# A change to a kernel

A Trainium2 kernel in raw Bass. Each change is traced through the code before it is run; then its result is given, and at the end why.

## The inputs

From the reference program:

~~~python
kernel_name = 'mk_adj_resnorm_d4_adj_r2_b6daa0'
~~~

The reference program's inputs, by name, type and shape:

~~~text
x: float32 [32, 256, 384]
adj: bool [32, 256, 256]
L0_gnn_W: float32 [12, 384, 32]
L0_gnn_b: float32 [32]
L0_gnn_w_src: float32 [12, 32, 1]
L0_gnn_w_dst: float32 [12, 32, 1]
L0_gnn_H_w: float32 [384, 384]
L0_gnn_H_b: float32 [384]
L1_gnn_Wq: float32 [384, 384]
L1_gnn_bq: float32 [384]
L1_gnn_Wk: float32 [384, 384]
L1_gnn_bk: float32 [384]
L1_gnn_Wv: float32 [384, 384]
L1_gnn_bv: float32 [384]
L1_gnn_Wf: float32 [384, 384]
L1_gnn_bf: float32 [384]
L2_gnn_Wq: float32 [384, 384]
L2_gnn_bq: float32 [384]
L2_gnn_Wk: float32 [384, 384]
L2_gnn_bk: float32 [384]
L2_gnn_Wv: float32 [384, 384]
L2_gnn_bv: float32 [384]
L2_gnn_Wf: float32 [384, 384]
L2_gnn_bf: float32 [384]
L3_gnn_Wq: float32 [384, 384]
L3_gnn_bq: float32 [384]
L3_gnn_Wk: float32 [384, 384]
L3_gnn_bk: float32 [384]
L3_gnn_Wv: float32 [384, 384]
L3_gnn_bv: float32 [384]
L3_gnn_Wf: float32 [384, 384]
L3_gnn_bf: float32 [384]
~~~

## The kernel

This version passes the check below. Parts that the changes do not touch are left out, as marked.

~~~python
import concourse.bass as bass
from concourse import mybir
from contextlib import ExitStack
F32 = mybir.dt.float32
F32R = mybir.dt.float32r
BF16 = mybir.dt.bfloat16
U8 = mybir.dt.uint8
ALU = mybir.AluOpType
ACT = mybir.ActivationFunctionType
P = 128
B, N, D = 32, 256, 384
NT = N // P
DC = D // P
# ... lines 14 to 16 left out
HEADS, HEAD_DIM = 6, 64
# ... lines 18 to 21 left out
START = 4
def at(per_unit, half, u, n):
    return half * (2 * per_unit) + (u * per_unit + n + START)
def start(eng, *sems):
    for s in sems:
        eng.sem_inc(s, START)
def f32(ap):
    return ap.bitcast(F32)
def every_slot(eng, first, slot):
    last = first + (HALVES - 1)
# ... lines 32 to 34 left out
        half = first + pair
# ... lines 36 to 42 left out
def held(eng, sem, value, passed):
    eng.wait_ge(sem, value)
# ... lines 45 to 49 left out
def gat_phase(nc, x, adj, y, w, w_sd, b_row, hb_rows, ident_dram, sel_dram, fold_dram):
    STEPS = 9
    GROUPS = GAT_HEADS // 2
    with ExitStack() as ctx:
        def sb(name, shape, dt=F32):
            return ctx.enter_context(nc.sbuf_tensor("g_" + name, shape, dt))
        def sem(name):
            return ctx.enter_context(nc.semaphore("g_" + name))
        x_sb = [sb(f"x{p}", [P, NT, D]) for p in range(2)]
# ... lines 59 to 89 left out
        residual = [sb(f"residual{p}", [P, NT, D]) for p in range(2)]
# ... lines 91 to 98 left out
        cx_ps = [ctx.enter_context(nc.psum_tensor(f"g_cx{i}", [P, 512], F32)) for i in range(2)]
        pj_ps = [ctx.enter_context(nc.psum_tensor(f"g_pj{i}", [P, 512], F32)) for i in range(2)]
        passed = sem("passed")
        x_loaded = [sem(f"x_loaded{p}") for p in range(2)]
        stored = [sem(f"stored{p}") for p in range(2)]
        consts_loaded = sem("consts_loaded")
        consts_ready, zeros_ready, half_ready = sem("consts_ready"), sem("zeros_ready"), sem("half_ready")
        w_hi_done, w_split, hb_ready = sem("w_hi_done"), sem("w_split"), sem("hb_ready")
        mask_ready, x_share, x_used = sem("mask_ready"), sem("x_share"), sem("x_used")
        pj_made = sem("pj_made")
        pj_hi = sem("pj_hi")
        hi_copied = sem("hi_copied")
        pj_read = sem("pj_read")
        back_made, back_read = sem("back_made"), sem("back_read")
        scores, lrelu, maxed = sem("scores"), sem("lrelu"), sem("maxed")
        exped, inverted = sem("exped"), sem("inverted")
        transposed, pt_hi_done, pt_split = sem("transposed"), sem("pt_hi_done"), sem("pt_split")
        contexts, ctx_read, ctx_bias, ctx_min, ctx_exp, elu_done = (
            sem("contexts"), sem("ctx_read"), sem("ctx_bias"), sem("ctx_min"), sem("ctx_exp"), sem("elu_done"))
        gate_done = sem("gate_done")
        gated, summed, bn, aggr = sem("gated"), sem("summed"), sem("bn"), sem("aggr")
        var_eps, rstd_done, ln_done = sem("var_eps"), sem("rstd_done"), sem("ln_done")
        X, H, TT, G, SD, LAST = 0, 2, 4, 6, 7, 8
        ALL = tuple(range(DC))
        PE_PLAN = {0: [(X, ALL)], 1: [], 2: [(X + 1, ALL)], 3: [(H, (0, 1))], 4: [(H, (2,))], 5: [(H + 1, (0, 1))], 6: [(H + 1, (2,))],
                   7: [(TT, ALL)], 8: [(TT + 1, ALL), (G, (0,))], 9: [(G, (1, 2))], 10: [(SD, ALL)], 11: [(LAST, ALL)]}
        PLAN = {j: k for j, made in PE_PLAN.items() for k, chunks in made if DC - 1 in chunks}
        BACK_PLAN = {4: 0, 5: 1}
        BANK = {X: 0, X + 1: 1, H: 0, H + 1: 0, TT: 1, TT + 1: 0, G: 1, SD: 0, LAST: 1}
        HI_STEPS = {H: 1, H + 1: 2, SD: 3}
# ... lines 129 to 131 left out
        def step(half, u, k):
            return at(STEPS, half, u, k)
# ... lines 134 to 140 left out
        def _(sp):
            def load(half, u):
                s = half * 2 + u
                sp.dma_start(x_sb[u][:, :, :], x[bass.ds(s, 1), :, :].rearrange("o (t p) d -> p (o t) d", p=P)).then_inc(x_loaded[u], 16)
                sp.dma_start(adj_sb[u][:, :, :], adj[bass.ds(s, 1), :, :].rearrange("o (t p) d -> p (o t) d", p=P)).then_inc(x_loaded[u], 16)
            def store(half, u):
                held(sp, ln_done, at(NT, half, u, NT), passed)
                sp.dma_start(y[bass.ds(half * 2 + u, 1), :, :].rearrange("o (t p) d -> p (o t) d", p=P), out_sb[u][:, :, :]).then_inc(stored[u], 16)
            start(sp, *stored)
            load(0, 0)
            for tile, source in ((ident, ident_dram), (sel, sel_dram), (fold, fold_dram), (w_stage, w), (sd_stage, w_sd), (hb_stage, hb_rows)):
                sp.dma_start(tile[:], source).then_inc(consts_loaded, 16)
            sp.dma_start(b_sb[:, :], b_row.partition_broadcast(P)).then_inc(consts_loaded, 16)
# ... lines 154 to 168 left out
            for u in range(2):
                sp.wait_ge(stored[u], 16 * HALVES + START)
        @block.gpsimd
        def _(pool):
# ... lines 173 to 176 left out
            def make_mask(half, u, prev):
                if prev:
                    pool.wait_ge(scores, at(GAT_HEADS, *prev, GAT_HEADS))
                held(pool, x_loaded[u], half * 32 + 32, passed)
                pool.tensor_scalar(mask[u][:, :, :], adj_sb[u][:, :, :], -1.0, -MASKED_GAT, ALU.add, ALU.mult).then_inc(mask_ready, 1)
            def inverse_std(half, u, eps):
                held(pool, aggr, at(NT, half, u, NT), passed)
                pool.tensor_scalar(var[:, :], mv[:, :, 1], eps, None, ALU.add).then_inc(var_eps, 1)
# ... lines 185 to 191 left out
            def total(half, u):
                held(pool, gated, at(1, half, u, 1), passed)
                pool.tensor_tensor(mix[:, :, :], mix[:, :, :], residual[u][:, :, :], ALU.add).then_inc(summed, 1)
            def share_of_x(half, u):
                pool.wait_ge(summed, at(1, half, u, -1))
                held(pool, gate_done, at(NT, half, u, NT), passed)
                pool.tensor_scalar(residual[u][:, :, :], gate[u][:, :, :], -1.0, 3.0, ALU.mult, ALU.add).then_inc(x_share, 1)
                pool.wait_ge(x_share, at(1, half, u, 1))
                pool.tensor_tensor(residual[u][:, :, :], residual[u][:, :, :], x_sb[u][:, :, :], ALU.mult).then_inc(x_used, 1)
            def layer_norm(half, u):
                pool.wait_ge(stored[u], half * 16 + START)
                held(pool, rstd_done, at(1, half, u, 1), passed)
                for t in range(NT):
                    pool.tensor_scalar(out_sb[u][:, t, :], mix[:, t, :], mv[:, t, 0:1], rstd[:, t:t + 1], ALU.subtract, ALU.mult).then_inc(ln_done, 1)
# ... lines 206 to 225 left out
        def _(act):
            start(act, pj_hi, lrelu, exped, pt_hi_done, ctx_read, ctx_exp, gate_done)
            act.wait_ge(consts_loaded, 7 * 16)
            for m in range(2):
                act.activation(w_hi[:, m], w_stage[:, m], ACT.Identity).then_inc(w_hi_done, 1)
            act.activation(sd_hi[:, :, :], sd_stage[:, :, :], ACT.Identity).then_inc(w_hi_done, 1)
            act.activation(hb_hi[:, :], hb_stage[:, :], ACT.Identity).then_inc(w_hi_done, 1)
            act.wait_ge(w_hi_done, 4)
            act.activation(hb[0:32, :], hb_hi[0:32, :], ACT.Identity)
            act.activation(ones[:, :], hb_stage[:, 0:P], ACT.Identity, scale=0.0, bias=1.0).then_inc(hb_ready, 1)
            act.wait_ge(zeros_ready, 2)
            def hi_of_step(half, u, k, prev):
                ps = pj_bank(k)
                act.wait_ge(pj_made, step(half, u, k) + 1)
                if k == SD:
                    act.activation(sd[u][:, :], ps[:, 0:N], ACT.Identity).then_inc(pj_hi, 1)
# ... lines 242 to 249 left out
                last.then_inc(pj_hi, 1)
            def gate_tanh(half, u, k):
# ... lines 252 to 254 left out
                act.wait_ge(pj_made, step(half, u, k) + 1)
                act.activation(gate[u][:, t, :], pj_bank(k)[:, 0:D], ACT.Tanh, scale=0.5).then_inc(gate_done, 1)
            def slot(cur, nxt, prev):
                for j in range(GAT_HEADS):
                    if cur:
                        act.wait_ge(scores, at(GAT_HEADS, *cur, j + 1))
                        act.wait_ge(exped, at(GAT_HEADS, *cur, j - 2))
                        act.activation(v_sb[:, j % 3], z_ps[j % 2][:, :, :], ACT.Relu, scale=-0.8).then_inc(lrelu, 1)
                    if head := behind(cur, prev, GAT_HEADS, j, 1):
                        half, u, h = head
                        act.wait_ge(maxed, at(GAT_HEADS, half, u, h + 1))
                        act.wait_ge(transposed, at(GAT_HEADS, half, u, h - 3))
                        for t in range(NT):
                            last = act.activation(exps[:, h % 4, t, :], v_sb[:, h % 3, t, :], ACT.Exp, scale=-1.0,
                                                  bias=nmax[:, u, h, t:t + 1], accum_out=sums[:, u, h, t:t + 1])
                        last.then_inc(exped, 1)
                    if nxt and PLAN.get(j) in HI_STEPS:
                        hi_of_step(*nxt, PLAN[j], prev)
                    if head := behind(cur, prev, GAT_HEADS, j, T_LAG):
# ... lines 274 to 276 left out
                        act.activation(pt_hi[:, h % 3], pt_ps[h % 2][:, :, :], ACT.Identity).then_inc(pt_hi_done, 1)
                    head = behind(cur, prev, GAT_HEADS, j, C_LAG)
                    if head and head[2] % 2 == 1:
# ... lines 280 to 282 left out
                        act.activation(ct[u][:, c, :], cx_ps[c % 2][:, 0:N], ACT.Identity).then_inc(ctx_read, 1)
# ... lines 284 to 286 left out
                    if nxt and PLAN.get(j) in (G, LAST):
                        gate_tanh(*nxt, PLAN[j])
            every_slot(act, 0, slot)
        @block.vector
        def _(dve):
            start(dve, pj_read, hi_copied, back_read, maxed, inverted, pt_split, ctx_min, elu_done, gated, bn, aggr)
# ... lines 293 to 295 left out
            dve.tensor_copy(sel_src[:, :, :], sel[:, 1, :].unsqueeze(2).to_broadcast([P, GAT_HEADS, N])).then_inc(consts_ready, 1)
            for m in range(2):
                dve.wait_ge(w_hi_done, m + 1)
                dve.tensor_tensor(w_lo[:, m], w_stage[:, m], f32(w_hi[:, m]), ALU.subtract).then_inc(w_split, 1)
            dve.wait_ge(w_hi_done, 3)
            dve.tensor_tensor(sd_lo[:, :, :], sd_stage[:, :, :], f32(sd_hi[:, :, :]), ALU.subtract).then_inc(w_split, 1)
            dve.wait_ge(w_hi_done, 4)
            dve.tensor_tensor(hb[32:64, :], hb_stage[32:64, :], f32(hb_hi[32:64, :]), ALU.subtract).then_inc(w_split, 1)
            def lo_of_step(half, u, k):
                ps = pj_bank(k)
                if k in COPY_STEPS:
                    hi, lo, first = (xt_hi, xt_lo, X) if k < H else (tt_hi, tt_lo, TT)
                    cols = slice((k - first) * P, (k - first + 1) * P)
                    src = ps[:, 0:D].rearrange("p (c n) -> p c n", c=DC)
                    dve.wait_ge(pj_made, step(half, u, k) + 1)
                    dve.tensor_copy(hi[:, :, cols], src).then_inc(hi_copied, 1)
                    dve.wait_ge(hi_copied, at(len(COPY_STEPS), half, u, COPY_STEPS[k]))
                    dve.tensor_tensor(lo[:, :, cols], src, f32(hi[:, :, cols]), ALU.subtract).then_inc(pj_read, 1)
                    return
                dve.wait_ge(pj_hi, at(len(HI_STEPS), half, u, HI_STEPS[k]))
                if k in (H, H + 1):
                    src = ps[:, 0:D].rearrange("p (c b e) -> p c b e", b=2, e=GAT_DIM)
                    for b, (hi, lo) in enumerate(parts(u, k - H)):
                        last = dve.tensor_tensor(lo, src[:, :, b, :], f32(hi), ALU.subtract)
                    last.then_inc(pj_read, 1)
                elif k == SD:
                    for q in (1, 3):
                        rows = slice(32 * q, 32 * q + 32)
                        last = dve.tensor_tensor(sd[u][rows, :], ps[rows, 0:N], f32(sd[u][rows, :]), ALU.subtract)
                    last.then_inc(pj_read, 1)
            def invert(half, u):
                dve.wait_ge(exped, at(GAT_HEADS, half, u, GAT_HEADS))
# ... lines 328 to 337 left out
            def elu_and_gate(half, u):
                dve.wait_ge(ctx_exp, at(1, half, u, 1))
                dve.scalar_tensor_tensor(cx[:, :, :], ce[:, :, :], -1.0, cx[:, :, :], ALU.add, ALU.max).then_inc(elu_done, 1)
                dve.wait_ge(elu_done, at(1, half, u, 1))
                dve.wait_ge(ln_done, at(NT, half, u, 0))
                dve.scalar_tensor_tensor(mix[:, :, :], gate[u][:, :, :], 1.0, cx[:, :, :], ALU.add, ALU.mult).then_inc(gated, 1)
# ... lines 344 to 350 left out
            def slot(cur, nxt, prev):
                for j in range(GAT_HEADS):
                    if cur:
                        held(dve, lrelu, at(GAT_HEADS, *cur, j + 1), passed)
                        for t in range(NT):
                            last = dve.tensor_tensor_reduce(
                                out=v_sb[:, j % 3, t, :], in0=z_ps[j % 2][:, t, :], in1=v_sb[:, j % 3, t, :], scale=-1.0,
                                scalar=BIG, op0=ALU.add, op1=ALU.min, accum_out=nmax[:, cur[1], j, t:t + 1])
                        last.then_inc(maxed, 1)
                    if prev and j - 1 in BACK_PLAN:
                        divide(*prev, BACK_PLAN[j - 1])
                    if prev and j == 9:
                        elu_and_gate(*prev)
                    if nxt and PLAN.get(j) in READ_STEPS:
                        lo_of_step(*nxt, PLAN[j])
                    if head := behind(cur, prev, GAT_HEADS, j, T_LAG):
                        half, u, h = head
                        dve.wait_ge(pt_hi_done, at(GAT_HEADS, half, u, h + 1))
                        dve.tensor_tensor(pt_lo[:, h % 3], pt_ps[h % 2][:, :, :], f32(pt_hi[:, h % 3]), ALU.subtract).then_inc(pt_split, 1)
# ... lines 370 to 377 left out
        def _(pe):
            start(pe, pj_made, back_made, scores, transposed, contexts)
            def make_step(half, u, k, chunks):
                ps = pj_bank(k)
                if chunks[0] == 0:
                    if k == X:
                        pe.wait_ge(pj_read, reads(half, u, SD) - len(READ_STEPS))
                    elif k == TT:
                        pe.wait_ge(back_read, at(NT, half, u, -NT))
                        pe.wait_ge(pj_hi, at(len(HI_STEPS), half, u, HI_STEPS[H + 1]))
                    elif k in (X + 1, LAST):
                        pe.wait_ge(gate_done, at(NT, half, u, 0 if k == X + 1 else 1))
                    else:
                        pe.wait_ge(pj_read, reads(half, u, {H: X, H + 1: H, TT + 1: H + 1, G: TT, SD: TT + 1}[k]))
                if k in (X, X + 1):
                    t = k - X
                    pe.wait_ge(x_loaded[u], half * 32 + 32)
                    for c in chunks:
                        last = pe.transpose(ps[:, c * P:(c + 1) * P], x_sb[u][:, t, c * P:(c + 1) * P], ident[:, :])
                elif k in (H, H + 1, G, LAST):
# ... lines 398 to 400 left out
                    for c in chunks:
                        last = product(pe, ps[:, 0:D], (xt_hi[:, c, rows], xt_lo[:, c, rows]), (w_hi[:, m, c, :], w_lo[:, m, c, :]),
                                       first=c == 0, last=m == 0 and c == DC - 1)
                    if m == 1 and DC - 1 in chunks:
                        last = pe.matmul(ps[:, 0:D], ones[:, :], hb[:, :], start=False, stop=True)
                elif k in (TT, TT + 1):
                    t = k - TT
                    for c in chunks:
                        last = pe.transpose(ps[:, c * P:(c + 1) * P], th[:, t, c * P:(c + 1) * P], ident[:, :])
                else:
                    for c in chunks:
                        last = product(pe, ps[:, 0:N], (sd_hi[:, c, :], sd_lo[:, c, :]), (tt_hi[:, c, :], tt_lo[:, c, :]),
                                       first=c == 0, last=c == DC - 1)
                if DC - 1 in chunks:
                    last.then_inc(pj_made, 1)
            def make_back(half, u, t, cur, nxt):
                if t == 0:
                    pe.wait_ge(ctx_read, at(GROUPS, half, u, GROUPS))
                    if nxt:
                        pe.wait_ge(pj_read, reads(*nxt, X + 1))
                    else:
                        pe.wait_ge(gate_done, at(NT, *(cur or (half, u)), NT))
                else:
                    pe.wait_ge(back_read, at(NT, half, u, t))
                for c in range(GROUPS):
                    last = pe.matmul(back_bank[:, c * 2 * GAT_DIM:(c + 1) * 2 * GAT_DIM], ct[u][:, c, t * P:(t + 1) * P], fold[:, :], start=True, stop=True)
                last.then_inc(back_made, 1)
            def slot(cur, nxt, prev):
                for j in range(GAT_HEADS):
                    if cur:
                        half, u = cur
                        if j == 0:
                            pe.wait_ge(pj_read, reads(half, u, SD))
                            pe.wait_ge(mask_ready, at(1, half, u, 1))
                        pe.wait_ge(maxed, at(GAT_HEADS, half, u, j - 1))
# ... lines 436 to 443 left out
                    if head := behind(cur, prev, GAT_HEADS, j, T_LAG):
                        half, u, h = head
                        pe.wait_ge(exped, at(GAT_HEADS, half, u, h + 1))
# ... lines 447 to 451 left out
                    if head := behind(cur, prev, GAT_HEADS, j, C_LAG):
# ... lines 453 to 457 left out
                        for kt in range(NT):
                            for part in (pt_lo, pt_hi):
                                last = pe.matmul(cx_ps[c % 2][:, 0:N], h_split[u][:, kt, h, :], part[:, h % 3, kt, :],
# ... lines 461 to 463 left out
                    if prev and j in BACK_PLAN:
                        make_back(*prev, BACK_PLAN[j], cur, nxt)
# ... lines 466 to 470 left out
def attention_phase(nc, y, adj, w, b_col, b_row, ident_dram):
    STEPS = 7
    Q, K, V, O = range(4)
    with ExitStack() as ctx:
        def sb(name, shape, dt=F32):
            return ctx.enter_context(nc.sbuf_tensor("a_" + name, shape, dt))
        def sem(name):
            return ctx.enter_context(nc.semaphore("a_" + name))
        x_sb = [sb(f"x{p}", [P, NT, D]) for p in range(2)]
        adj_sb = [sb(f"adj{p}", [P, NT, N], U8) for p in range(2)]
# ... lines 481 to 488 stand in the diff
        qk_hi = [sb(f"qk_hi{p}", [P, DC, 2, N], F32R) for p in range(2)]
        qk_lo = [sb(f"qk_lo{p}", [P, DC, 2, N], F32R) for p in range(2)]
        v = sb("v", [P, NT, D])
        v_hi = [sb(f"v_hi{p}", [P, NT, HEADS, P], F32R) for p in range(2)]
        v_lo = [sb(f"v_lo{p}", [P, NT, HEADS, P], F32R) for p in range(2)]
        logits = sb("logits", [P, 2, NT, N])
        probs = sb("probs", [P, 4, NT, N])
        nmax = sb("nmax", [P, 2, HEADS, NT])
        sums = sb("sums", [P, 2, HEADS, NT])
        recs = sb("recs", [P, 2, HEADS, NT])
        pt_hi, pt_lo = sb("pt_hi", [P, 2, NT, N], F32R), sb("pt_lo", [P, 2, NT, N], F32R)
        ct_hi, ct_lo = sb("ct_hi", [P, DC, N], F32R), sb("ct_lo", [P, DC, N], F32R)
        residual = [sb(f"residual{p}", [P, NT, D]) for p in range(2)]
# ... lines 502 to 507 left out
        s_ps = [ctx.enter_context(nc.psum_tensor(f"a_s{i}", [P, NT, N], F32)) for i in range(2)]
        pt_ps = [ctx.enter_context(nc.psum_tensor(f"a_pt{i}", [P, NT, N], F32)) for i in range(2)]
        cx_ps = [ctx.enter_context(nc.psum_tensor(f"a_cx{i}", [P, 512], F32)) for i in range(2)]
        pj_ps = [ctx.enter_context(nc.psum_tensor(f"a_pj{i}", [P, 512], F32)) for i in range(2)]
        passed = sem("passed")
        x_loaded = [sem(f"x_loaded{p}") for p in range(2)]
        stored = [sem(f"stored{p}") for p in range(2)]
        ident_loaded, w_loaded = sem("ident_loaded"), sem("w_loaded")
        half_ready, zeros_ready = sem("half_ready"), sem("zeros_ready")
        w_hi_done, w_split, b_ready = sem("w_hi_done"), sem("w_split"), sem("b_ready")
        mask_ready, x_biased = sem("mask_ready"), sem("x_biased")
# ... lines 519 to 524 stand in the diff
        inverted, normed = sem("inverted"), sem("normed")
        transposed, pt_hi_done, pt_split = sem("transposed"), sem("pt_hi_done"), sem("pt_split")
        contexts, ct_hi_done, ct_split = sem("contexts"), sem("ct_hi_done"), sem("ct_split")
        bn, aggr, var_eps, rstd_done, ln_done = sem("bn"), sem("aggr"), sem("var_eps"), sem("rstd_done"), sem("ln_done")
        X, C, VS = 0, 2, 5
        HI_STEPS = VS
        BACK_AT = VS
        PLAN = {0: X, 2: C + 1, 3: C + 2, 5: VS + 1}
        LATE_PLAN = {0: X + 1, 1: C, 4: VS}
        BACK_PLAN, LATE_BACK_PLAN = {4: 1}, {3: 0}
        T_LAG, C_LAG = 2, 3
        W_DMAS = 3 * 16
        def step(half, u, k):
            return at(STEPS, half, u, k)
        def pj_bank(u, k):
            return pj_ps[(u + 1 + k) % 2]
        def back_bank(u, t):
            return pj_ps[(u + 1 + BACK_AT + t) % 2]
        def head_rows(h):
            return slice((h % 2) * HEAD_DIM, (h % 2 + 1) * HEAD_DIM)
        def samples(half, u):
            return y[bass.ds(half * 2 + u, 1), :, :].rearrange("o (t p) d -> p (o t) d", p=P)
        block = ctx.enter_context(nc.Block())
        def layers(eng, begin, slot):
            with eng.Fori(0, LAYERS) as layer:
                begin(layer)
                every_slot(eng, layer * HALVES, slot)
        @block.sync
        def _(sp):
            def load(pair, u):
                sp.dma_start(x_sb[u][:, :, :], samples(pair, u)).then_inc(x_loaded[u], 16)
# ... lines 556 to 563 stand in the diff
            def load_again(half, u, pair):
                held(sp, x_biased, at(1, half, u, 1), passed)
                load(pair, u)
            def layer_samples(layer, more):
                first = layer * HALVES
                for u in range(2):
                    load_again(first, u, 1)
                with sp.Fori(0, HALVES - 2) as pair:
# ... lines 572 to 580 left out
            start(sp, *stored)
            sp.dma_start(ident[:, :], ident_dram).then_inc(ident_loaded, 16)
# ... lines 583 to 585 left out
            with sp.Fori(0, LAYERS - 1) as layer:
                held(sp, w_split, layer * 4 + 4, passed)
                held(sp, b_ready, layer + 1, passed)
                load_weights(layer + 1)
                layer_samples(layer, True)
            layer_samples(LAYERS - 1, False)
            for u in range(2):
                sp.wait_ge(stored[u], 16 * HALVES * LAYERS + START)
        @block.gpsimd
        def _(pool):
            start(pool, mask_ready, x_biased, v_split, rstd_done, var_eps, ln_done)
            pool.memset(half_neg[:, :], -0.5).then_inc(half_ready, 1)
            for p in range(2):
                pool.memset(f32(v_hi[p][:, :, :, :]), 0.0).then_inc(zeros_ready, 1)
                pool.memset(f32(v_lo[p][:, :, :, :]), 0.0).then_inc(zeros_ready, 1)
            pool.wait_ge(half_ready, 1)
            pool.wait_ge(zeros_ready, 4)
            def make_mask(half, u):
                held(pool, x_loaded[u], half * 32 + 32, passed)
                pool.tensor_scalar(mask[u][:, :, :], adj_sb[u][:, :, :], -1.0, -NEG * HEAD_DIM ** 0.5, ALU.add, ALU.mult).then_inc(mask_ready, 1)
            def add_output_bias(half, u):
# ... lines 607 to 613 stand in the diff
                src = v[:, t, :].rearrange("p (h two d) -> p h two d", two=2, d=HEAD_DIM)
                for s in range(2):
                    hi, lo = (x[u][:, t, s::2, s * HEAD_DIM:(s + 1) * HEAD_DIM] for x in (v_hi, v_lo))
                    last = pool.tensor_tensor(lo, src[:, :, s, :], f32(hi), ALU.subtract)
                last.then_inc(v_split, 1)
            def inverse_std(half, u, eps):
                held(pool, aggr, at(NT, half, u, NT), passed)
                pool.tensor_scalar(var[:, :], mv[:, :, 1], eps, None, ALU.add).then_inc(var_eps, 1)
                pool.wait_ge(var_eps, at(1, half, u, 1))
                pool.tensor_tensor(rstd[:, :], var[:, :], half_neg[:, :], ALU.pow).then_inc(rstd_done, 1)
            def layer_norm(half, u):
                pool.wait_ge(stored[u], half * 16 + START)
                held(pool, rstd_done, at(1, half, u, 1), passed)
                for t in range(NT):
                    pool.tensor_scalar(out_sb[u][:, t, :], mix[:, t, :], mv[:, t, 0:1], rstd[:, t:t + 1], ALU.subtract, ALU.mult).then_inc(ln_done, 1)
            def begin(layer):
                pool.wait_ge(b_ready, layer + 1)
            def slot(cur, nxt, prev):
                for j in range(HEADS):
                    if nxt and j == 0:
                        make_mask(*nxt)
                    if nxt and j == 5:
                        add_output_bias(*nxt)
                        for t in range(NT):
                            low_v(*nxt, t)
                    if prev and j == 4:
                        inverse_std(*prev, EPS)
                        layer_norm(*prev)
# ... lines 642 to 653 stand in the diff
                    last.then_inc(v_hi_done, 1)
                    return
                act.wait_ge(pj_made, step(half, u, k) + 1)
                if k < C:
                    cols = slice((k - X) * P, (k - X + 1) * P)
                    act.activation(xt_hi[:, :, cols], ps[:, 0:D].rearrange("p (c n) -> p c n", c=DC), ACT.Identity).then_inc(pj_hi, 1)
                else:
                    c = k - C
                    for m in (Q, K):
                        last = act.activation(qk_hi[u][:, c, m, :], ps[:, m * N:(m + 1) * N], ACT.Identity, bias=bc[:, m, c:c + 1])
                    last.then_inc(pj_hi, 1)
            def begin(layer):
                act.wait_ge(w_loaded, layer * W_DMAS + W_DMAS)
                act.wait_ge(back_made, layer * (NT * B) + START)
                for m in range(4):
                    act.activation(w_hi[:, m], w_stage[:, m], ACT.Identity).then_inc(w_hi_done, 1)
                act.wait_ge(b_ready, layer + 1)
                act.wait_ge(zeros_ready, 4)
            def slot(cur, nxt, prev):
                for j in range(HEADS):
                    if nxt and j - 1 in LATE_PLAN:
                        hi_of_step(*nxt, LATE_PLAN[j - 1])
                    if head := behind(cur, prev, HEADS, j, 1):
                        half, u, h = head
                        i = (HEADS * u + h) % 4
                        act.wait_ge(maxed, at(HEADS, half, u, h + 1))
                        act.wait_ge(transposed, at(HEADS, half, u, h - 3))
                        for t in range(NT):
                            last = act.activation(probs[:, i, t, :], logits[:, h % 2, t, :], ACT.Exp, scale=-1.0,
                                                  bias=nmax[:, u, h, t:t + 1], accum_out=sums[:, u, h, t:t + 1])
                        last.then_inc(exped, 1)
                    if nxt and j in PLAN and PLAN[j] < VS:
                        hi_of_step(*nxt, PLAN[j])
                    if head := behind(cur, prev, HEADS, j, T_LAG):
                        half, u, h = head
                        act.wait_ge(transposed, at(HEADS, half, u, h + 1))
                        act.wait_ge(contexts, at(HEADS, half, u, h - 1))
                        act.activation(pt_hi[:, h % 2], pt_ps[h % 2][:, :, :], ACT.Identity).then_inc(pt_hi_done, 1)
                    head = behind(cur, prev, HEADS, j, C_LAG)
                    if head and head[2] % 2 == 1:
                        half, u, h = head
# ... lines 695 to 701 stand in the diff
        @block.vector
        def _(dve):
# ... lines 704 to 715 stand in the diff
                    dve.tensor_tensor(xt_lo[:, :, cols], ps[:, 0:D].rearrange("p (c n) -> p c n", c=DC), f32(xt_hi[:, :, cols]), ALU.subtract).then_inc(pj_read, 1)
                else:
                    c = k - C
                    for m in (Q, K):
                        last = dve.scalar_tensor_tensor(qk_lo[u][:, c, m, :], ps[:, m * N:(m + 1) * N], bc[:, m, c:c + 1],
                                                        f32(qk_hi[u][:, c, m, :]), ALU.add, ALU.subtract)
                    last.then_inc(pj_read, 1)
            def normalise(half, u, h):
                dve.wait_ge(exped, at(HEADS, half, u, h + 1))
                dve.reciprocal(recs[:, u, h, :], sums[:, u, h, :]).then_inc(inverted, 1)
                dve.wait_ge(inverted, at(HEADS, half, u, h + 1))
                for t in range(NT):
                    last = dve.tensor_scalar(probs[:, (HEADS * u + h) % 4, t, :], probs[:, (HEADS * u + h) % 4, t, :], recs[:, u, h, t:t + 1], None, ALU.mult)
                last.then_inc(normed, 1)
# ... lines 730 to 738 stand in the diff
                    dve.tensor_tensor(w_lo[:, m], w_stage[:, m], f32(w_hi[:, m]), ALU.subtract).then_inc(w_split, 1)
            def add_back(half, u, t):
                dve.wait_ge(x_biased, at(1, half, u, 1))
                dve.wait_ge(ln_done, at(NT, half, u, 0))
                dve.wait_ge(back_made, at(NT, half, u, t + 1))
                dve.tensor_tensor(mix[:, t, :], back_bank(u, t)[:, 0:D], residual[u][:, t, :], ALU.add).then_inc(back_read, 1)
            def statistics(half, u):
# ... lines 746 to 751 left out
            def slot(cur, nxt, prev):
                for j in range(HEADS):
                    if cur:
                        half, u = cur
                        if j == 0:
                            dve.wait_ge(mask_ready, at(1, half, u, 1))
                        dve.wait_ge(scores, at(HEADS, half, u, j + 1))
                        held(dve, exped, at(HEADS, half, u, j - 1), passed)
                        for t in range(NT):
                            last = dve.tensor_tensor_reduce(
# ... lines 762 to 774 stand in the diff
                    if head := behind(cur, prev, HEADS, j, T_LAG):
                        half, u, h = head
                        dve.wait_ge(pt_hi_done, at(HEADS, half, u, h + 1))
                        dve.tensor_tensor(pt_lo[:, h % 2], pt_ps[h % 2][:, :, :], f32(pt_hi[:, h % 2]), ALU.subtract).then_inc(pt_split, 1)
                    head = behind(cur, prev, HEADS, j, C_LAG)
                    if head and head[2] % 2 == 1:
# ... lines 781 to 787 stand in the diff
        @block.tensor
# ... lines 789 to 797 stand in the diff
                    pe.wait_ge(x_loaded[u], half * 32 + 32)
                    for c in range(DC):
                        last = pe.transpose(ps[:, c * P:(c + 1) * P], x_sb[u][:, t, c * P:(c + 1) * P], ident[:, :])
                elif k < VS:
                    cols = slice((k - C) * P, (k - C + 1) * P)
                    for m in (Q, K):
                        for c in range(DC):
                            last = product(pe, ps[:, m * N:(m + 1) * N], (w_hi[:, m, c, cols], w_lo[:, m, c, cols]), (xt_hi[:, c, :], xt_lo[:, c, :]),
                                           first=c == 0, last=c == DC - 1)
                else:
                    rows = slice((k - VS) * P, (k - VS + 1) * P)
                    for c in range(DC):
# ... lines 810 to 822 stand in the diff
                    last = product(pe, back_bank(u, t)[:, 0:D], (ct_hi[:, c, rows], ct_lo[:, c, rows]), (w_hi[:, O, c, :], w_lo[:, O, c, :]),
                                   first=c == 0, last=c == DC - 1)
                last.then_inc(back_made, 1)
            def begin(layer):
                pe.wait_ge(w_split, layer * 4 + 4)
                pe.wait_ge(back_read, layer * (NT * B) + START)
            def slot(cur, nxt, prev):
                for j in range(HEADS):
# ... lines 831 to 837 stand in the diff
                            nodes = slice(t * P, (t + 1) * P)
                            last = product(pe, s_ps[j % 2][:, t, :], (qk_hi[u][rows, c, Q, nodes], qk_lo[u][rows, c, Q, nodes]),
                                           (qk_hi[u][rows, c, K, :], qk_lo[u][rows, c, K, :]))
                        last.then_inc(scores, 1)
# ... lines 842 to 848 stand in the diff
                        pe.wait_ge(normed, at(HEADS, half, u, h + 1))
                        pe.wait_ge(pt_split, at(HEADS, half, u, h - 1))
                        for t in range(NT):
                            for kt in range(NT):
                                last = pe.transpose(pt_ps[h % 2][:, kt, t * P:(t + 1) * P], probs[:, i, t, kt * P:(kt + 1) * P], ident[:, :])
                        last.then_inc(transposed, 1)
                    if head := behind(cur, prev, HEADS, j, C_LAG):
                        half, u, h = head
                        c = h // 2
                        pe.wait_ge(pt_split, at(HEADS, half, u, h + 1))
                        if h == 0:
                            pe.wait_ge(v_split, at(NT, half, u, NT))
                        if h % 2 == 0:
                            pe.wait_ge(ct_split, at(DC, half, u, c - 1))
                        for kt in range(NT):
                            last = product(pe, cx_ps[(3 * u + c) % 2][:, 0:N], (v_hi[u][:, kt, h, :], v_lo[u][:, kt, h, :]),
                                           (pt_hi[:, h % 2, kt, :], pt_lo[:, h % 2, kt, :]),
                                           first=h % 2 == 0 and kt == 0, last=h % 2 == 1 and kt == NT - 1)
                        last.then_inc(contexts, 1)
# ... lines 868 to 874 stand in the diff
def build(nc, x, adj, gat_w, gat_sd, gat_b, gat_hb, att_w, att_b_col, att_b_row, ident, sel, fold, y):
    gat_phase(nc, x, adj, y, gat_w, gat_sd, gat_b, gat_hb, ident, sel, fold)
    attention_phase(nc, y, adj, att_w, att_b_col, att_b_row, ident)
def kernel(**inputs):
    import numpy as np
    import concourse.bacc as bacc
    from concourse.bass_utils import run_bass_kernel_spmd
    a = {name: np.asarray(value) for name, value in inputs.items()}
    def rows_in(mats):
        return np.ascontiguousarray(np.stack([m.reshape(DC, P, -1) for m in mats]).transpose(2, 0, 1, 3))
    w_heads = a["L0_gnn_W"].transpose(1, 0, 2).reshape(D, D)
    w_sd = np.zeros((D, P), np.float32)
# ... lines 887 to 890 left out
    sel = np.zeros((P, 2, GAT_HEADS), np.float32)
    for h in range(GAT_HEADS):
        for q in range(4):
            sel[32 * q + h, q // 2, h] = 1.0
    names = [f"L{layer}_gnn_" for layer in range(1, LAYERS + 1)]
    arrays = {
        "x": np.ascontiguousarray(a["x"]),
        "adj": np.ascontiguousarray(a["adj"]),
        "gat_w": rows_in([w_heads, a["L0_gnn_H_w"].T]),
        "gat_sd": rows_in([w_sd])[:, 0],
# ... lines 901 to 908 stand in the diff
    }
    arrays = {n: np.ascontiguousarray(v) for n, v in arrays.items()}
    nc = bacc.Bacc("TRN2", target_bir_lowering=False, num_devices=1)
    drams = [nc.dram_tensor(n, v.shape, mybir.dt.from_np(v.dtype), kind="ExternalInput").ap() for n, v in arrays.items()]
    y = nc.dram_tensor("y", (B, N, D), F32, kind="ExternalOutput").ap()
    build(nc, *drams, y)
    return run_bass_kernel_spmd(nc, [arrays], core_ids=[0]).results[0]["y"]
~~~

## The check

Each version is built for the chip and then run in the instruction-level simulator with its race detector on. The run must end, and the outputs must be finite and agree with the reference within bounds. A version can fail by a data race, a semaphore race, a deadlock, NaN or inf, wrong values, a read of memory that it has not written, or a refusal by the build. The simulator fills memory that was never written with NaN and refuses most reads of bytes that still belong to an earlier tile. The race detector takes semaphore waits and drains, with what follows from them, as order. Queue order serves between TensorE's matmuls and transposes, except in the row-tile case below; on another engine it does not order a compute instruction's write after an earlier compute instruction's read, whatever the distance. It also counts as data races, when nothing orders them, two engines on one PSUM bank and 32-partition quadrant, reads included; two matmuls from different row tiles of one tiling mode into one bank and quadrant; and two Pool instructions in which different Q7 cores both read or both write the same 16 partitions, the cores being counted from each operand's start partition. A wait on an engine's compute instruction covers its earlier compute instructions. Most reads of SBUF or PSUM bytes last written under another tensor's name are refused, padding included.

## Change 1, to the kernel above

~~~diff
--- before.py
+++ after.py
@@ -481,8 +481,8 @@
         mask = [sb(f"mask{p}", [P, NT, N]) for p in range(2)]
         w_stage = sb("w_stage", [P, 4, DC, D])
         w_hi, w_lo = sb("w_hi", [P, 4, DC, D], F32R), sb("w_lo", [P, 4, DC, D], F32R)
-        bc_stage, br_stage = sb("bc_stage", [P, 2, DC]), sb("br_stage", [P, 2, D])
-        bc, br = sb("bc", [P, 2, DC]), sb("br", [P, 2, D])
+        bc_stage, br_stage = sb("bc_stage", [P, 3, DC]), sb("br_stage", [P, D])
+        bc, br = sb("bc", [P, 3, DC]), sb("br", [P, D])
         ident = sb("ident", [P, P])
         half_neg = sb("half_neg", [P, NT])
         xt_hi, xt_lo = sb("xt_hi", [P, DC, N], F32R), sb("xt_lo", [P, DC, N], F32R)
@@ -519,6 +519,7 @@
         pj_made = sem("pj_made")
         pj_hi = sem("pj_hi")
         pj_read = sem("pj_read")
+        v_read = sem("v_read")
         back_made, back_read = sem("back_made"), sem("back_read")
         v_hi_done, v_split = sem("v_hi_done"), sem("v_split")
         scores, maxed, exped = sem("scores"), sem("maxed"), sem("exped")
@@ -556,8 +557,8 @@
                 sp.dma_start(adj_sb[u][:, :, :], adj[bass.ds(pair * 2 + u, 1), :, :].rearrange("o (t p) d -> p (o t) d", p=P)).then_inc(x_loaded[u], 16)
             def load_weights(layer):
                 sp.dma_start(w_stage[:, :, :, :], w[bass.ds(layer, 1), :, :].rearrange("o p n -> p (o n)").rearrange("p (m c n) -> p m c n", m=4, c=DC)).then_inc(w_loaded, 16)
-                sp.dma_start(bc_stage[:, :, :], b_col[bass.ds(layer, 1), :, :].rearrange("o p n -> p (o n)").rearrange("p (m c) -> p m c", m=2)).then_inc(w_loaded, 16)
-                sp.dma_start(br_stage[:, :, :], b_row[bass.ds(layer, 1), :].rearrange("o n -> (o n)").rearrange("(m n) -> m n", m=2).partition_broadcast(P)).then_inc(w_loaded, 16)
+                sp.dma_start(bc_stage[:, :, :], b_col[bass.ds(layer, 1), :, :].rearrange("o p n -> p (o n)").rearrange("p (m c) -> p m c", m=3)).then_inc(w_loaded, 16)
+                sp.dma_start(br_stage[:, :], b_row[bass.ds(layer, 1), :].rearrange("o n -> (o n)").partition_broadcast(P)).then_inc(w_loaded, 16)
             def store(half, pair, u):
                 held(sp, ln_done, at(NT, half, u, NT), passed)
                 sp.dma_start(samples(pair, u), out_sb[u][:, :, :]).then_inc(stored[u], 16)
@@ -607,7 +608,7 @@
                 pool.wait_ge(pj_made, step(half, u, C))
                 pool.wait_ge(back_read, at(NT, half, u, -NT))
                 for t in range(NT):
-                    last = pool.tensor_tensor(residual[u][:, t, :], x_sb[u][:, t, :], br[:, 1, :], ALU.add)
+                    last = pool.tensor_tensor(residual[u][:, t, :], x_sb[u][:, t, :], br[:, :], ALU.add)
                 last.then_inc(x_biased, 1)
             def low_v(half, u, t):
                 pool.wait_ge(v_hi_done, at(NT, half, u, t + 1))
@@ -642,12 +643,15 @@
             layers(pool, begin, slot)
         @block.scalar
         def _(act):
-            start(act, pj_hi, v_hi_done, exped, pt_hi_done, ct_hi_done)
+            start(act, pj_hi, v_read, v_hi_done, exped, pt_hi_done, ct_hi_done)
             def hi_of_step(half, u, k):
                 ps = pj_bank(u, k)
                 if k >= VS:
                     t = k - VS
-                    act.wait_ge(pj_read, step(half, u, k) + 1)
+                    act.wait_ge(pj_made, step(half, u, k) + 1)
+                    act.wait_ge(v_split, at(NT, half, u, 0))
+                    act.activation(v[:, t, :], ps[:, 0:D], ACT.Identity).then_inc(v_read, 1)
+                    act.wait_ge(v_read, at(NT, half, u, t + 1))
                     src = v[:, t, :].rearrange("p (h two d) -> p h two d", two=2, d=HEAD_DIM)
                     for s in range(2):
                         last = act.activation(v_hi[u][:, t, s::2, s * HEAD_DIM:(s + 1) * HEAD_DIM], src[:, :, s, :], ACT.Identity)
@@ -695,7 +699,7 @@
                         c = h // 2
                         act.wait_ge(contexts, at(HEADS, half, u, h + 1))
                         act.wait_ge(back_made, at(NT, half, u, 0))
-                        act.activation(ct_hi[:, c, :], cx_ps[(3 * u + c) % 2][:, 0:N], ACT.Identity).then_inc(ct_hi_done, 1)
+                        act.activation(ct_hi[:, c, :], cx_ps[(3 * u + c) % 2][:, 0:N], ACT.Identity, bias=bc[:, V, c:c + 1]).then_inc(ct_hi_done, 1)
                     if nxt and j in PLAN and PLAN[j] >= VS:
                         hi_of_step(*nxt, PLAN[j])
             layers(act, begin, slot)
@@ -704,12 +708,6 @@
             start(dve, pj_read, back_read, maxed, inverted, normed, pt_split, ct_split, bn, aggr)
             def lo_of_step(half, u, k):
                 ps = pj_bank(u, k)
-                if k >= VS:
-                    t = k - VS
-                    dve.wait_ge(pj_made, step(half, u, k) + 1)
-                    dve.wait_ge(v_split, at(NT, half, u, 0))
-                    dve.tensor_tensor(v[:, t, :], ps[:, 0:D], br[:, 0, :], ALU.add).then_inc(pj_read, 1)
-                    return
                 dve.wait_ge(pj_hi, at(HI_STEPS, half, u, k + 1))
                 if k < C:
                     cols = slice((k - X) * P, (k - X + 1) * P)
@@ -730,9 +728,10 @@
             def begin(layer):
                 dve.wait_ge(w_loaded, layer * W_DMAS + W_DMAS)
                 dve.wait_ge(x_biased, layer * B + START)
-                dve.wait_ge(pj_hi, layer * (HI_STEPS * B) + START)
+                dve.wait_ge(ct_hi_done, layer * (DC * B) + START)
+                dve.wait_ge(ct_split, layer * (DC * B) + START)
                 dve.tensor_copy(bc[:, :, :], bc_stage[:, :, :])
-                dve.tensor_copy(br[:, :, :], br_stage[:, :, :]).then_inc(b_ready, 1)
+                dve.tensor_copy(br[:, :], br_stage[:, :]).then_inc(b_ready, 1)
                 dve.wait_ge(b_ready, layer + 1)
                 for m in range(4):
                     dve.wait_ge(w_hi_done, layer * 4 + m + 1)
@@ -762,13 +761,13 @@
                                 out=logits[:, j % 2, t, :], in0=s_ps[j % 2][:, t, :], in1=mask[u][:, t, :], scale=-HEAD_DIM ** -0.5,
                                 scalar=BIG, op0=ALU.add, op1=ALU.min, accum_out=nmax[:, u, j, t:t + 1])
                         last.then_inc(maxed, 1)
-                    if nxt and j - 1 in LATE_PLAN:
+                    if nxt and LATE_PLAN.get(j - 1, VS) < VS:
                         lo_of_step(*nxt, LATE_PLAN[j - 1])
                     if prev and j - 1 in LATE_BACK_PLAN:
                         add_back(*prev, LATE_BACK_PLAN[j - 1])
                     if head := behind(cur, prev, HEADS, j, 1):
                         normalise(*head)
-                    if nxt and j in PLAN:
+                    if nxt and PLAN.get(j, VS) < VS:
                         lo_of_step(*nxt, PLAN[j])
                     if prev and j in BACK_PLAN:
                         add_back(*prev, BACK_PLAN[j])
@@ -781,7 +780,8 @@
                         half, u, h = head
                         c = h // 2
                         dve.wait_ge(ct_hi_done, at(DC, half, u, c + 1))
-                        dve.tensor_tensor(ct_lo[:, c, :], cx_ps[(3 * u + c) % 2][:, 0:N], f32(ct_hi[:, c, :]), ALU.subtract).then_inc(ct_split, 1)
+                        dve.scalar_tensor_tensor(ct_lo[:, c, :], cx_ps[(3 * u + c) % 2][:, 0:N], bc[:, V, c:c + 1],
+                                                 f32(ct_hi[:, c, :]), ALU.add, ALU.subtract).then_inc(ct_split, 1)
                     if prev and j == 4:
                         statistics(*prev)
             layers(dve, begin, slot)
@@ -789,9 +789,12 @@
         def _(pe):
             def make_step(half, u, k):
                 ps = pj_bank(u, k)
-                n = step(half, u, k)
-                pe.wait_ge(pj_read, n if k == C else n - 1)
-                if k in (BACK_AT, BACK_AT + 1):
+                if k in (X, X + 1):
+                    pe.wait_ge(v_read, at(NT, half, u, k - X - 1))
+                elif k < VS:
+                    pe.wait_ge(pj_read, at(HI_STEPS, half, u, k if k == C else k - 1))
+                else:
+                    pe.wait_ge(pj_read, at(HI_STEPS, half, u, k - 1))
                     pe.wait_ge(back_read, at(NT, half, u, k - BACK_AT - 3))
                 if k < C:
                     t = k - X
@@ -810,13 +813,13 @@
                         last = product(pe, ps[:, 0:D], (xt_hi[:, c, rows], xt_lo[:, c, rows]), (w_hi[:, V, c, :], w_lo[:, V, c, :]),
                                        first=c == 0, last=c == DC - 1)
                 last.then_inc(pj_made, 1)
-            def make_back(half, u, t, nxt):
+            def make_back(half, u, t, cur, nxt):
                 if t == 0:
                     pe.wait_ge(ct_split, at(DC, half, u, DC))
                 if nxt:
-                    pe.wait_ge(pj_read, step(*nxt, BACK_AT - 1 + t))
+                    pe.wait_ge(pj_read, at(HI_STEPS, *nxt, BACK_AT - 1 + t))
                 else:
-                    pe.wait_ge(pj_read, step(half, u, STEPS))
+                    pe.wait_ge(v_read, at(NT, *(cur or (half, u)), NT))
                     pe.wait_ge(back_read, at(NT, half, u, 0))
                 rows = slice(t * P, (t + 1) * P)
                 for c in range(DC):
@@ -831,7 +834,7 @@
                     if cur:
                         half, u = cur
                         if j == 0:
-                            pe.wait_ge(pj_read, step(half, u, VS))
+                            pe.wait_ge(pj_read, at(HI_STEPS, half, u, HI_STEPS))
                         pe.wait_ge(maxed, at(HEADS, half, u, j - 1))
                         c, rows = j // 2, head_rows(j)
                         for t in range(NT):
@@ -842,7 +845,7 @@
                     if nxt and j in PLAN:
                         make_step(*nxt, PLAN[j])
                     if prev and j in BACK_PLAN:
-                        make_back(*prev, BACK_PLAN[j], nxt)
+                        make_back(*prev, BACK_PLAN[j], cur, nxt)
                     if head := behind(cur, prev, HEADS, j, T_LAG):
                         half, u, h = head
                         i = (HEADS * u + h) % 4
@@ -868,7 +871,7 @@
                     if nxt and j in LATE_PLAN:
                         make_step(*nxt, LATE_PLAN[j])
                     if prev and j in LATE_BACK_PLAN:
-                        make_back(*prev, LATE_BACK_PLAN[j], nxt)
+                        make_back(*prev, LATE_BACK_PLAN[j], cur, nxt)
             start(pe, pj_made, back_made, scores, transposed, contexts)
             pe.wait_ge(ident_loaded, 16)
             layers(pe, begin, slot)
@@ -901,8 +904,8 @@
         "gat_b": np.tile(a["L0_gnn_b"], GAT_HEADS),
         "gat_hb": np.concatenate([np.tile(np.concatenate([a["L0_gnn_H_b"][None], np.zeros((31, D), np.float32)]), (2, 1))]),
         "att_w": np.stack([rows_in([a[n + m] for m in ("Wq", "Wk", "Wv", "Wf")]).reshape(P, -1) for n in names]),
-        "att_b_col": np.stack([rows_in([a[n + m].reshape(D, 1) for m in ("bq", "bk")]).reshape(P, -1) for n in names]),
-        "att_b_row": np.stack([np.concatenate([a[n + m] for m in ("bv", "bf")]) for n in names]),
+        "att_b_col": np.stack([rows_in([a[n + m].reshape(D, 1) for m in ("bq", "bk", "bv")]).reshape(P, -1) for n in names]),
+        "att_b_row": np.stack([a[n + "bf"] for n in names]),
         "ident": np.eye(P, dtype=np.float32),
         "sel": sel,
         "fold": np.kron(np.eye(2), np.tile(np.eye(GAT_DIM), (2, 1))).astype(np.float32),
~~~

### Trace

1. Hunks in order.
- Tiles: `bc_stage`, `bc` become [P, 3, DC]; `br_stage`, `br` become [P, D].
- New semaphore `v_read`.
- `load_weights`: `m=3` for the column biases, a single row bias.
- Pool `add_output_bias`: reads `br[:, :]`.
- ACT `hi_of_step`, k >= VS: ACT copies PSUM to `v[:, t, :]`, increments `v_read` and waits on it. It no longer waits on `pj_read`.
- ACT `ct_hi` gains `bias=bc[:, V, c:c + 1]`.
- DVE `lo_of_step`: the VS branch is removed, with its waits on `pj_made` and `v_split`.
- DVE `begin`: the `pj_hi` wait becomes `ct_hi_done` and `ct_split` waits.
- DVE slot: VS and VS+1 are excluded from both plan calls.
- DVE `ct_lo` becomes `scalar_tensor_tensor` with the bias.
- PE `make_step`, `make_back`, slot: waits use `at(HI_STEPS, ...)` and `v_read`.
- Host: bv moves to the column array and bf stays a row.

2. Does moving bv keep the values? The context matmul consumes transposes of `probs`, taken after `normed`, so every row sums to 1 and P(V + bv) = PV + bv. Feature c*128+p sits on partition p of chunk c, since head h = 2c+s fills columns s*64 of `v_hi`. `rows_in` gives [P, 3, DC, 1], so `bc[:, 2, c]` is bv of that feature. `ct_lo` subtracts `ct_hi` from the same biased sum. The values close.

3. Are shapes and operands legal? 9 column values per partition match `m=3`; the row is 384 values broadcast to [P, 384], and Pool reads only SBUF. `ct_lo` has one PSUM tensor input, one SBUF tensor and an SBUF pointer scalar, the form already used for `qk_lo`. The Trainium skill, on PSUM, allows VectorE one PSUM tensor input. ACT reads PSUM and writes fp32 SBUF. This closes.

4. PE banks, with `pj_bank` = (u+1+k)%2. For sample s, u=0: k=0..6 use banks 1,0,1,0,1,0,1. For u=1: 0,1,0,1,0,1,0. X at u=1 takes bank 0, last used by VS of u=0; it waits on `v_read` at -1, the first of the previous sample's two increments. X+1 waits at 0, the second. C waits `pj_read` at 2, C+1 at 2, C+2 at 3, VS at 4, VS+1 at 5; each covers the previous step in its bank. VS and VS+1 also wait for `back_read` at -3 and -2, which are the two reads of sample s-2. The first sample gives 3 and 4 for X and X+1, met by START=4 from `start(act, ..., v_read, ...)`. The banks close.

5. `make_back`: with `nxt`, t=0 waits for 4 and t=1 for 5 of its `pj_read`, covering C+1 and C+2. Without `nxt`, it waits for both `v_read` of `cur`, plus earlier `back_read`. For cur = 31 (u=1), VS+1 uses bank 0 and back 0 of sample 30 also uses bank 0; the wait covers it. At a new layer PE `begin` waits for all `back_read`. This closes.

6. Is `bc` rewritten too early? `ct_hi_done` at layer*96+4 covers ACT's reads, the earlier `qk_hi` reads included, because a wait on an engine's compute instruction covers its earlier compute instructions. `ct_split` covers DVE's reads. `br` is read by Pool and covered by `x_biased`. This closes.

7. Is there a cycle? PE's VS (late, j=4) needs DVE reads through j=2 and back 0, which DVE reads at j=4. PE's VS+1 (j=5) needs back 1, read by DVE at j=4. ACT reads VS at the start of its j=5 and VS+1 at its end. `v_split` at 0 is the previous sample. For their banks, PE's next X and X+1 need only those ACT reads. No cycle appears.

8. `v` itself: ACT writes it after `v_split` at 0; Pool's increments there follow `v_hi_done`, so ACT's and Pool's older reads are ordered. ACT's own read after its write waits on `v_read`. Pool reads after `v_hi_done`. This closes.

9. What did the removed DVE step order besides `v`? Old chain in slot s-1 (cur = s-1, nxt = s): DVE at j=5 issued the head-5 `tensor_tensor_reduce` with `in1=mask[u][:, t, :]`, then `lo_of_step` for VS+1 with `.then_inc(pj_read, 1)`. ACT waited for that `pj_read` before `v_hi`, and Pool's `low_v(*nxt, 1)` waited on `v_hi_done`. Pool therefore knew that all six mask reads of sample s-1 were done.

10. Who needs that fact? In slot s Pool starts with `make_mask(*nxt)` for sample s+1, of the same parity u as s-1. Its printed wait is `held(pool, x_loaded[u], half * 32 + 32, passed)`, then it writes `mask[u]`. Example: s=1. Slot 0: DVE reads `mask[0]` for sample 0, heads 0..5. Slot 1: Pool writes `mask[0]` for sample 2.

11. Does some other path in the new code order head 5's read before that write? Pool's waits in slot 0:
- `low_v(1, t=1)` needs `v_hi_done`. ACT's part of slot 0 up to there waits for `maxed` of at most head 4 (lag 1, `h + 1` = 5 at j=5).
- ACT waits for `pj_made` of VS+1. PE before it waits for `maxed` at j-1 = 4 (heads 0..3), `pj_read` 5 of sample 1 (DVE j=3), and `back_read` up to -2 (DVE j=4 when a prev exists).
- `add_output_bias` waits for `pj_made` and old `back_read`. `inverse_std` waits for `aggr`, at j=4 when a prev exists.

None reaches DVE's head 5 at j=5. ACT first waits for `maxed` 6 at j=0 of slot 1, after the `v_hi_done` in question.

12. Could `x_loaded` carry it? The load of sample 2 into `x_sb[0]` is gated by `x_biased` of sample 0, incremented by Pool one slot before sample 0's scores. SP's store waits use `ln_done`. A store of s-1 ahead of the load of s+1 would need the layer norm in slot s at j=4, after the `make_mask` that needs the load, so that order cannot be what carries it. Some lines of the SP loop and the rest of `held` are left out; `held` is printed starting with its `wait_ge`, and nothing printed adds a wait on `maxed`. The GAT phase's `make_mask` has an explicit `scores` wait on prev; the attention one has none.

13. Forecast. Values, banks, bias reloads and `v` hold. The fault is a lost write-after-read order: Pool's write of `mask[u]` for sample s+1 against DVE's head-5 read of `mask[u]` for sample s-1. It recurs from the first slots on, and between engines the detector takes only waits and drains, with what follows from them, as order, so real timing does not excuse it. No build, deadlock or value fault comes ahead of it. A data race is expected.

Verdict before the run: it fails with a data race (chance of passing: 8 in 100).

### Result

The version failed with a data race.

~~~text
RaceCondition: Single-core race (core 0)
WRITE(a_mask0) without proper synchronization with prior op READ(a_mask0) which is DVE instruction #2754, but this WRITE is only synchronized with DVE instructions through #2751.
Prior Instruction I-4341 : DVE TENSOR_TENSOR_REDUCE_ADD_MIN out=[dt.float32@a_logits_set+512:[[1024, 128], [1, 256]], dt.float32@a_nmax_set+10:[[24, 128], [1, 1]]] in=[dt.float32@a_s1_set:[[512, 128], [1, 256]], dt.float32@a_mask0_set:[[512, 128], [1, 256]], 300000000000000000000000000000000000000, -0.125] isa_opcode=174 verify=True op_name=TENSOR_TENSOR_REDUCE_ADD_MIN rd1_en=True subdim=0 shape=CustomDveShape.TTSS imm2=0.0 row=1 perf_max=0 stateful=False 
Current Instruction I-3495 :  PL TensorScalarPtr out=[dt.float32@a_mask0_set:[[512, 128], [1, 512]]] in=[dt.uint8@a_adj0_set:[[512, 128], [1, 512]], -1, 72000000000000000] op0=AluOpType.add reverse0=False op1=AluOpType.mult reverse1=False apply_transpose=False is_tensor_scalar_addr=False is_scalar_tensor_tensor=False is_tensor_tensor_scan=False negate_second_output=False  update:S[a_mask_ready]++1
~~~

## Trying a fix

Steps 9 to 11 found it. The prior READ, DVE #2754 (I-4341), is head 5, `t` 0: `a_nmax_set+10`, `a_s1_set`, `a_mask0_set`. Pool's `make_mask` WRITE, I-3495, is synchronized only through DVE #2751. It needs a wait for `prev`'s last `maxed`.

~~~diff
--- before.py
+++ after.py
@@ -633,4 +633,6 @@
                 for j in range(HEADS):
                     if nxt and j == 0:
+                        if prev:
+                            pool.wait_ge(maxed, at(HEADS, *prev, HEADS))
                         make_mask(*nxt)
                     if nxt and j == 5:
~~~

The sixth `maxed` of `prev` follows every read of that mask. DVE reaches it in the slot before, so the wait closes no cycle. Without `prev`, Pool's `b_ready` wait covers the earlier layer. Only DVE increments `maxed`, so its later increments follow the counted ones. The remaining risk is another order that the removed DVE step carried, in lines left out; the printed banks and buffers show none. Chance of passing: 88 in 100.

The patched version passed the check.

The pass confirms that ordering Pool's `make_mask` after the sixth `maxed` of `prev` closes the race and that no further fault shows; the patched version was not run on a chip. The patch cures the fault. It gives up only the overlap of the mask write with head 5 of the sample before, which the kernel before the change did not have either, and keeps the whole change.

## Why change 1 failed

The deciding rule comes from the check: between engines only waits and drains, with what follows from them, count as order. The Trainium skill's architecture page agrees that the engines run in parallel and that unsynchronised access to the same memory is a real hazard.

Before the change, the `pj_read` increment of DVE's VS+1 step, awaited by ACT and passed on through `v_hi_done`, protected the mask. `make_mask` waited by itself only on `x_loaded`. A chip could therefore compute head 5 with another sample's mask; whether timing ever brings that about is not run.

The trace in hindsight. Steps 9 to 11 decided it, and they hold: step 9 found the order carried by the removed `pj_read` increment, and step 11 showed that Pool's waits reached no head-5 read. Step 12 rested partly on left-out lines of the SP loop and of `held`; the message settles that they supply no such order. The patched version's pass supports the closures on values, banks, bias reloads and deadlock in the simulator.

To carry over. When a step is removed or moves from one engine to another, list what else its old semaphore increment proved about earlier instructions on the old engine, and check that every access that relied on that indirect order still has some chain of waits, such as the rewrite of a mask two samples later.
